# A change to a kernel

A Trainium2 kernel in raw Bass. Each change is traced through the code before it is run; then its result is given, and at the end why.

## The inputs

From the reference program:

~~~python
kernel_name = 'mk_gnn_resnorm_d4_gnn_r16_982e66'
~~~

The reference program's inputs, by name, type and shape:

~~~text
x: float32 [3125, 128]
src: int32 [103125]
dst: int32 [103125]
edge_type_3: int32 [103125]
L0_gnn_W: float32 [3, 128, 128]
L0_gnn_a_src: float32 [3, 128]
L0_gnn_a_dst: float32 [3, 128]
L0_gnn_b: float32 [3, 128]
L1_gnn_g_in: float32 [128]
L1_gnn_be_in: float32 [128]
L1_gnn_w1: float32 [128, 256]
L1_gnn_b1: float32 [256]
L1_gnn_g1: float32 [256]
L1_gnn_be1: float32 [256]
L1_gnn_w2: float32 [256, 128]
L1_gnn_b2: float32 [128]
L1_gnn_g2: float32 [128]
L1_gnn_be2: float32 [128]
L2_gnn_W: float32 [3, 128, 128]
L2_gnn_att_src: float32 [3, 4, 32]
L2_gnn_att_dst: float32 [3, 4, 32]
L2_gnn_bias: float32 [3, 128]
L2_gnn_rel_w: float32 [3]
L3_gnn_wq: float32 [128, 128]
L3_gnn_bq: float32 [128]
L3_gnn_wk: float32 [128, 128]
L3_gnn_bk: float32 [128]
L3_gnn_wv: float32 [128, 128]
L3_gnn_bv: float32 [128]
L3_gnn_wo: float32 [128, 128]
L3_gnn_bo: float32 [128]
L3_gnn_w1: float32 [128, 512]
L3_gnn_b1: float32 [512]
L3_gnn_w2: float32 [512, 128]
L3_gnn_b2: float32 [128]
L3_gnn_g1: float32 [128]
L3_gnn_be1: float32 [128]
L3_gnn_g2: float32 [128]
L3_gnn_be2: float32 [128]
~~~

## The kernel

This version passes the check below. Parts that the changes do not touch are left out, as marked.

~~~python
from contextlib import ExitStack
import concourse.bass as bass
from concourse import mybir
F32 = mybir.dt.float32
F16 = mybir.dt.float16
BF16 = mybir.dt.bfloat16
I32 = mybir.dt.int32
ALU = mybir.AluOpType
ACT = mybir.ActivationFunctionType
AX = mybir.AxisListType
N = 3125
P = 125
NB = N // P
D = 128
PAD = 128
E = 103125
CH = P
NCH = E // CH
R = 3
DG = 5
NG = N // DG
GW = R * NB * DG
GE = GW + 1
WIN = 3
# ... lines 25 to 37 left out
def ready_first(eng, *values):
    for value in values:
        eng.compute_val(value)
# ... lines 41 to 43 left out
        sb = lambda name, shape, dt: ctx.enter_context(nc.sbuf_tensor(name, shape, dt))
# ... lines 45 to 59 left out
        t1 = sb("t1", [P, NCH], F32)
# ... lines 61 to 70 left out
        loaded, iotas, own, mmout, mmin, wout, win_in, shared = (S("prep_" + n) for n in
            ("loaded", "iotas", "own", "mmout", "mmin", "wout", "win", "shared"))
# ... lines 73 to 93 left out
            def _(pool):
                pool.iota(ci[:], [[1, NCH]], channel_multiplier=0).then_inc(iotas, 1)
                pool.iota(gi[:], [[P, DG]], channel_multiplier=1).then_inc(iotas, 1)
                pool.iota(ti[:], [[GW, NG]], channel_multiplier=0).then_inc(iotas, 1)
                pool.iota(ki[:], [[1, GE]], channel_multiplier=0).then_inc(iotas, 1)
                pool.wait_ge(need_ready, 1)
                pool.partition_all_reduce(alln[:], big[:], P, bass.bass_isa.ReduceOp.max).then_inc(shared, 1)
# ... lines 101 to 147 left out
def count_edges(nc, K, S):
    OHS = 5
    SLOTS = 25
    STEPS = NCH // SLOTS
    with ExitStack() as ctx:
        sb = lambda name, shape, dt: ctx.enter_context(nc.sbuf_tensor(name, shape, dt))
# ... lines 154 to 260 left out
    loaded, cleared, made = S("const_loaded"), S("const_cleared"), S("const_made")
    with nc.Block() as block:
        @block.sync
        def _(sp):
            sp.dma_start(K.x[:], K.x_in.rearrange("(b p) f -> p b f", p=P)).then_inc(loaded, 16)
            sp.dma_start(K.cols[:], K.cols_in).then_inc(loaded, 16)
            sp.dma_start(K.wext[:, :, 0:D], K.w_in.rearrange("k f j -> f k j")).then_inc(loaded, 16)
            sp.wait_ge(loaded, 48)
        @block.gpsimd
        def _(pool):
            pool.memset(K.ident[:], 0.0).then_inc(cleared, 1)
            pool.memset(K.ident16[:], 0.0).then_inc(cleared, 1)
            pool.memset(K.zeros[:], 0.0).then_inc(made, 1)
            pool.wait_ge(cleared, 2)
            for m in (K.ident, K.ident16):
                pool.affine_select(out=m[:], in_=m[:], compare_op=ALU.not_equal, fill=1.0, base=0,
                                   pattern=[[-1, 128]], channel_multiplier=1).then_inc(made, 1)
# ... lines 278 to 280 left out
        sb = lambda name, shape, dt: ctx.enter_context(nc.sbuf_tensor(name, shape, dt))
# ... lines 282 to 306 left out
            def _(pe):
                for k in range(6):
                    pe.transpose(K.ps[:, k, 0:D], K.wext[:, k, 0:D], K.ident[:]).then_inc(turned, 1)
                pe.wait_ge(filled, 27)
                for k in range(6):
                    pe.wait_ge(moved, k + 1)
                    pe.matmul(K.ps[:, k, D:D + 8], wt[:, k], a[:, k], start=True, stop=True).then_inc(scored, 1)
@phase
def turn_to_columns(nc, K, S, tag, src, dst, bias=None, add=None):
# ... lines 316 to 318 left out
        def _(pe):
            for k in range(NB):
                pe.transpose(K.ps[:, k // 4, (k % 4) * P:(k % 4 + 1) * P], src[0:P, k, 0:D],
                             K.ident[0:P, 0:P]).then_inc(turned, 1)
# ... lines 323 to 328 left out
        def _(v):
            for bank in range(0, 7, 2):
                out, got = move(v, bank)
                v.tensor_scalar(out, got, 1.0 if bias is None else bias, None, ALU.mult if bias is None else ALU.add)
        @block.scalar
        def _(act):
            for bank in range(1, 7, 2):
                out, got = move(act, bank)
                act.activation(out, got, ACT.Identity, bias=0.0 if bias is None else bias)
@phase
def turn_to_rows(nc, K, S, tag, src, dst, residual=None):
# ... lines 340 to 342 left out
        def _(pe):
            for k in range(NB):
                pe.transpose(K.ps[0:P, k // 4, (k % 4) * D:(k % 4 + 1) * D], src[:, k * P:(k + 1) * P],
                             K.ident[:]).then_inc(turned, 1)
        @block.vector
        def _(v):
            for bank in range(7):
                v.wait_ge(turned, min(4 * bank + 4, NB))
                n = min(4, NB - 4 * bank)
                out = dst[0:P, 4 * bank:4 * bank + n, 0:D]
                got = K.ps[0:P, bank, 0:n * D].rearrange("p (b f) -> p b f", f=D)
                if residual is None:
                    v.tensor_copy(out, got)
                else:
                    v.tensor_tensor(out, got, residual[0:P, 4 * bank:4 * bank + n, 0:D], ALU.add)
@phase
def batch_norm(nc, K, S, tag, z, out, g=None, b=None, relu=False):
    with ExitStack() as ctx:
        sb = lambda name, shape, dt: ctx.enter_context(nc.sbuf_tensor(tag + name, shape, dt))
        st = sb("st", [D, 7, 6], F32)
        mv = sb("mv", [D, 2], F32)
        sc = sb("sc", [D, 2], F32)
        own, rstd = S(tag + "_own"), S(tag + "_rstd")
        with nc.Block() as block:
            @block.vector
            def _(v):
                link = Chain(v, own)
                for m in range(7):
                    ins = v.bn_stats(st[:, m], z[:, 500 * m:min(500 * m + 500, N)])
# ... lines 372 to 386 left out
            def _(act):
                act.wait_ge(own, 3)
                act.activation(mv[:, 1:2], mv[:, 1:2], ACT.Sqrt).then_inc(rstd, 1)
                act.wait_ge(own, 5 + (g is not None) + (b is not None))
                act.activation(out[:, 1700:N], z[:, 1700:N], ACT.Relu if relu else ACT.Identity,
                               bias=sc[:, 1:2], scale=sc[:, 0:1])
@phase
def layer_norm(nc, K, S, tag, x):
    with ExitStack() as ctx:
        sb = lambda name, shape, dt: ctx.enter_context(nc.sbuf_tensor(tag + name, shape, dt))
        st = sb("st", [P, NB, 6], F32)
        mv = sb("mv", [P, NB, 2], F32)
        own, rstd = S(tag + "_own"), S(tag + "_rstd")
        with nc.Block() as block:
            @block.vector
            def _(v):
                link = Chain(v, own)
                for k in range(NB):
                    ins = v.bn_stats(st[:, k], x[:, k])
                link(ins)
                for k in range(NB):
                    ins = v.bn_aggr(mv[:, k], st[:, k])
                link(ins)
                link(v.tensor_scalar(mv[:, :, 1], mv[:, :, 1], EPS, None, ALU.add))
                v.wait_ge(rstd, 1)
                link(v.reciprocal(mv[:, :, 1], mv[:, :, 1]))
                for k in range(NB):
                    v.tensor_scalar(x[:, k], x[:, k], mv[:, k, 0:1], mv[:, k, 1:2], ALU.subtract, ALU.mult)
            @block.scalar
            def _(act):
                act.wait_ge(own, 3)
                act.activation(mv[:, :, 1], mv[:, :, 1], ACT.Sqrt).then_inc(rstd, 1)
@phase
def scores(nc, K, S, tag, k, H, F, T):
    FH = D // H
    with ExitStack() as ctx:
        sb = lambda name, shape, dt: ctx.enter_context(nc.sbuf_tensor(tag + name, shape, dt))
# ... lines 424 to 438 stand in the diff
                for m in range(7):
                    w = min(500, N - 500 * m)
                    pe.matmul(K.ps[0:H, m, 0:w], K.wext[:, k, D + H:D + 2 * H], K.zT[:, 500 * m:500 * m + w],
                              start=True, stop=True).then_inc(adp, 1)
                for b in range(NB):
# ... lines 444 to 447 left out
                    pe.matmul(K.ps[0:P, b % 7, 0:W], K.zT[:, P * b:P * b + P], K.wext[:, k, 0:W],
                              start=True, stop=True).then_inc(proj, 1)
            @block.scalar
            def _(act):
                act.wait_ge(adz, 1)
                for m in range(7):
                    n = min(4, NB - 4 * m)
                    act.wait_ge(adp, m + 1)
                    act.activation(adr[:, 4 * m:4 * m + n, 0:P],
                                   K.ps[0:H, m, 0:n * P].rearrange("p (b c) -> p b c", c=P), ACT.Copy).then_inc(adt, 1)
                act.wait_ge(asr, 1)
                act.activation(u[:, 0], asg[:], ACT.Exp).then_inc(ur, 1)
# ... lines 460 to 479 stand in the diff
                sp.wait_ge(adt, 7)
                sp.dma_start(K.ad_rows[0:H], adr[:]).then_inc(adst, 16)
                sp.wait_ge(adst, 16)
            @block.vector
            def _(v):
                link = Chain(v, own)
                for b in range(NB):
                    v.wait_ge(proj, b + 1)
# ... lines 488 to 662 stand in the diff
        with nc.Block() as block:
            @block.vector
# ... lines 665 to 672 stand in the diff
                    v.reciprocal(K.dinv[:], K.dinv[:])
# ... lines 674 to 683 stand in the diff
        own = S(tag + "_own")
        with nc.Block() as block:
            @block.vector
            def _(v):
# ... lines 688 to 694 stand in the diff
                link(v.tensor_tensor(x4, x4, num[:, :, :, 0:32], ALU.add))
                v.scalar_tensor_tensor(K.x[:], K.rows[0:P, r * D:(r + 1) * D].unsqueeze(1).to_broadcast([P, NB, D]),
                                       wr, K.x[:], ALU.mult, ALU.add)
@phase
def relation_weights(nc, K, S):
    own, done = S("relw_own"), S("relw_exp")
    with ExitStack() as ctx:
        m = ctx.enter_context(nc.sbuf_tensor("relm", [128, 2], F32))
        with nc.Block() as block:
            @block.vector
            def _(v):
                link = Chain(v, own)
                link(v.tensor_copy(K.relw[:, 0:3], K.rows[:, ROW_RELW:ROW_RELW + 3]))
                link(v.tensor_reduce(m[:, 0:1], K.relw[:, 0:3], AX.X, ALU.max))
                link(v.tensor_scalar(K.relw[:, 0:3], K.relw[:, 0:3], m[:, 0:1], None, ALU.subtract))
                v.wait_ge(done, 1)
                link(v.tensor_reduce(m[:, 0:1], K.relw[:, 3:6], AX.X, ALU.add))
                link(v.reciprocal(m[:, 1:2], m[:, 0:1]))
                v.tensor_scalar(K.relw[:, 3:6], K.relw[:, 3:6], m[:, 1:2], None, ALU.mult)
            @block.scalar
            def _(act):
                act.wait_ge(own, 3)
                act.activation(K.relw[:, 3:6], K.relw[:, 0:3], ACT.Exp).then_inc(done, 1)
@phase
def split_parts(nc, K, S, tag, val, W, parts, scale=None):
    ready, part, rest = (S(tag + "_" + n) for n in ("ready", "part", "rest"))
    with nc.Block() as block:
        @block.vector
        def _(v):
            for q in range(5):
# ... lines 725 to 728 left out
                else:
                    v.sem_inc(ready, 1)
            for p in range(2):
                for q in range(5):
                    s = slice(5 * q, 5 * q + 5)
                    v.wait_ge(part, 5 * p + q + 1)
                    if p == 0:
                        v.wait_ge(ready, q + 1)
                    else:
                        v.wait_ge(rest, q + 1)
                    v.tensor_tensor(val[:, s], val[:, s], parts[:, s, p], ALU.subtract).then_inc(rest, 1)
        @block.scalar
        def _(act):
            for p in range(3):
                for q in range(5):
                    act.wait_ge(ready if p == 0 else rest, q + 1 if p == 0 else 5 * (p - 1) + q + 1)
                    act.activation(parts[:, 5 * q:5 * q + 5, p], val[:, 5 * q:5 * q + 5], ACT.Copy).then_inc(part, 1)
@phase
def gather_in(nc, K, S, tag, parts, dst):
    with ExitStack() as ctx:
        ct = ctx.enter_context(nc.sbuf_tensor(tag + "ct", [P, 5, 5, 5, PAD], F16))
        landed = [S(f"{tag}_landed{c}") for c in range(5)]
        used, drained = S(tag + "_used"), S(tag + "_drained")
        with nc.Block() as block:
            @block.sync
            def _(sp):
                with sp.Fori(0, 5) as g:
                    for c in range(5):
                        sp.wait_ge(used, 5 * g + c + 1)
                        sp.dma_start(ct[:, c], K.counts_all[:, bass.ds(5 * g, 5), 5 * c:5 * c + 5]).then_inc(landed[c], 16)
            @block.tensor
            def _(pe):
                pe.sem_inc(used, 5)
                with pe.Fori(0, 5) as g:
                    pe.wait_ge(drained, 5 * g + 5)
                    for c in range(5):
                        pe.wait_ge(landed[c], 16 * g + 16)
                        for j in range(5):
                            hi = 5 * c + j
                            for b in range(5):
                                for p in range(3):
                                    ins = pe.matmul(K.ps[:, b, 0:D], ct[:, c, b, j], parts[:, hi, p],
                                                    start=(hi == 0 and p == 0), stop=(hi == NB - 1 and p == 2))
                        ins.then_inc(used, 1)
            @block.vector
            def _(v):
                v.sem_inc(drained, 5)
                with v.Fori(0, 5) as g:
                    v.wait_ge(used, 5 * g + 10)
                    for b in range(5):
                        v.tensor_scalar(dst[:, bass.ds(5 * g + b, 1)].rearrange("p a f -> p (a f)"), K.ps[0:P, b, 0:D],
                                        K.dinv[:, bass.ds(5 * g + b, 1)], None, ALU.mult).then_inc(drained, 1)
@phase
def gather_out(nc, K, S, tag, parts, W, dst):
    with ExitStack() as ctx:
        sb = lambda name, shape, dt: ctx.enter_context(nc.sbuf_tensor(tag + name, shape, dt))
        ct = sb("ct", [P, 5, 5, 5, PAD], F16)
        cT = sb("cT", [128, 5, 5, PAD], F16)
        landed = [S(f"{tag}_landed{c}") for c in range(5)]
        turned, moved_v, moved_a, used, drained, cleared = (S(tag + "_" + n) for n in
                                                ("turned", "movedv", "moveda", "used", "drained", "cleared"))
        T16 = K.ps[:].bitcast(F16)
        with nc.Block() as block:
            @block.sync
            def _(sp):
                with sp.Fori(0, 5) as c:
                    for g in range(5):
                        sp.wait_ge(turned, 25 * c + 5 * g + 5)
                        sp.dma_start(ct[:, g], K.counts_all[:, 5 * g:5 * g + 5, bass.ds(5 * c, 5)]).then_inc(landed[g], 16)
# ... lines 798 to 800 left out
            def _(pe):
# ... lines 802 to 804 left out
                with pe.Fori(0, 5) as c:
                    for n in range(26):
                        if n < 25:
# ... lines 808 to 815 left out
                            for b in range(5):
                                ins = pe.transpose(T16[:, 5 + n % 3, b * PAD:b * PAD + P], ct[:, g, b, j],
                                                   K.ident16[0:P, 0:P])
                            ins.then_inc(turned, 1)
                        if n >= 1:
# ... lines 821 to 825 left out
                            for b in range(5):
                                for p in range(3):
                                    ins = pe.matmul(K.ps[:, j, 0:W], cT[0:P, m % 5, b], parts[:, 5 * g + b, p],
# ... lines 829 to 851 left out
            def _(act):
                act.wait_ge(cleared, 1)
                act.sem_inc(moved_a, 12)
                with act.Fori(0, 5) as c:
                    for n in range(1, 25, 2):
                        move(act, c, n, lambda o, i: act.activation(o, i, ACT.Copy), moved_a)
@phase
def linear_columns(nc, K, S, tag, outs):
    done, taken_a, taken_v = S(tag + "_done"), S(tag + "_takena"), S(tag + "_takenv")
    steps = [(o, m) for o in outs for m in range(7)]
    on_act = [o[3] is not None or (o[4] is None and m % 2 == 1) for o, m in steps]
    with nc.Block() as block:
        @block.tensor
        def _(pe):
            for n, ((dst, terms, bias, func, add), m) in enumerate(steps):
                if n >= 8:
                    a = on_act[n - 8]
                    pe.wait_ge(taken_a if a else taken_v, sum(x == a for x in on_act[:n - 7]))
                w = min(500, N - 500 * m)
                for i, (wt, src) in enumerate(terms):
                    ins = pe.matmul(K.ps[:, n % 8, 0:w], wt, src[:, 500 * m:500 * m + w], start=(i == 0),
                                    stop=(i == len(terms) - 1))
                ins.then_inc(done, 1)
        @block.scalar
        def _(act):
            for n, ((dst, terms, bias, func, add), m) in enumerate(steps):
                if on_act[n]:
                    w = min(500, N - 500 * m)
                    act.wait_ge(done, n + 1)
                    act.activation(dst[:, 500 * m:500 * m + w], K.ps[:, n % 8, 0:w], func or ACT.Identity,
                                   bias=bias).then_inc(taken_a, 1)
        @block.vector
        def _(v):
            for n, ((dst, terms, bias, func, add), m) in enumerate(steps):
                if not on_act[n]:
# ... lines 887 to 889 left out
                    if add is None:
                        v.tensor_scalar(dst[:, s], K.ps[:, n % 8, 0:w], bias, None, ALU.add).then_inc(taken_v, 1)
# ... lines 892 to 895 left out
def linear_rows(nc, K, S, tag, terms, W, dst, bias=None):
    done, taken = S(tag + "_done"), S(tag + "_taken")
    with nc.Block() as block:
        @block.tensor
        def _(pe):
            for b in range(NB):
                if b >= 8:
                    pe.wait_ge(taken, b - 7)
                for i, (src, wt) in enumerate(terms):
                    ins = pe.matmul(K.ps[0:P, b % 8, 0:W], src[:, P * b:P * b + P], wt, start=(i == 0),
                                    stop=(i == len(terms) - 1))
                ins.then_inc(done, 1)
        @block.vector
        def _(v):
            for b in range(NB):
                v.wait_ge(done, b + 1)
                if bias is None:
                    v.tensor_copy(dst[:, b, 0:W], K.ps[0:P, b % 8, 0:W]).then_inc(taken, 1)
                else:
                    v.tensor_tensor(dst[:, b, 0:W], K.ps[0:P, b % 8, 0:W], bias, ALU.add).then_inc(taken, 1)
@phase
def load(nc, K, S, tag, pairs):
    landed = S(tag + "_landed")
    with nc.Block() as block:
        @block.sync
        def _(sp):
            for dst, src in pairs:
                sp.dma_start(dst, src).then_inc(landed, 16)
            sp.wait_ge(landed, 16 * len(pairs))
@phase
def head_attention(nc, K, S, tag, qkv, ks, att):
    H, DH = 8, 16
    with ExitStack() as ctx:
        sb = lambda name, shape, dt: ctx.enter_context(nc.sbuf_tensor(tag + name, shape, dt))
# ... lines 930 to 933 left out
        own, mult, red, pown, edone = (S(tag + "_" + n) for n in ("own", "mult", "red", "pown", "exp"))
# ... lines 935 to 937 left out
        with nc.Block() as block:
            @block.vector
            def _(v):
# ... lines 941 to 945 left out
                for b in range(NB):
                    if b >= 2:
                        v.wait_ge(red, b - 1)
                    v.tensor_tensor(pr[:, b % 2], q[:, b].unsqueeze(2).to_broadcast([P, H, H, DH]),
                                    k[:, b].unsqueeze(1).to_broadcast([P, H, H, DH]), ALU.mult).then_inc(mult, 1)
                    v.wait_ge(mult, b + 1)
                    v.tensor_reduce(s[:, b], pr[:, b % 2], AX.X, ALU.add).then_inc(red, 1)
                v.wait_ge(red, NB)
                link(v.tensor_reduce(m[:], s[:], AX.X, ALU.max))
                link(v.tensor_tensor(s[:], s[:], m[:].unsqueeze(3).to_broadcast([P, NB, H, H]), ALU.subtract))
                v.wait_ge(edone, 1)
                link(v.tensor_reduce(m[:], s[:], AX.X, ALU.add))
                link(v.reciprocal(m[:], m[:]))
                link(v.tensor_tensor(s[:], s[:], m[:].unsqueeze(3).to_broadcast([P, NB, H, H]), ALU.mult))
                for b in range(NB):
                    v.wait_ge(red, NB + max(b - 1, 0))
                    prb = pr[:, b % 2].rearrange("p h g d -> p (h g d)").rearrange("p (h d g) -> p h d g", h=H, d=DH)
                    v.tensor_tensor(prb, s[:, b].unsqueeze(2).to_broadcast([P, H, DH, H]),
                                    vT[:, b].unsqueeze(1).to_broadcast([P, H, DH, H]), ALU.mult).then_inc(mult, 1)
                    v.wait_ge(mult, NB + b + 1)
                    v.tensor_reduce(att[:, b].rearrange("p (h d) -> p h d", h=H), prb, AX.X, ALU.add).then_inc(red, 1)
            @block.scalar
            def _(act):
# ... lines 969 to 974 stand in the diff
for _name, _n in COLS:
    COL[_name] = NCOL
    NCOL += _n
ROW_RELW = 3 * D
ROW_QKV = 3 * D + 3
# ... lines 980 to 982 left out
def build(nc, args, out):
    K, T = Names(), Names()
    K.src_t, K.dst_t, K.typ_t, K.dst_n = (args[n] for n in ("src_t", "dst_t", "typ_t", "dst_n"))
    K.x_in, K.w_in, K.cols_in, K.rows_in = (args[n] for n in ("x_in", "w_in", "cols_in", "rows_in"))
    K.w1_in, K.w2_in, K.wq_in, K.wk_in = (args[n] for n in ("w1_in", "w2_in", "wq_in", "wk_in"))
    K.wv_in, K.wo_in, K.fw1_in, K.fw2_in = (args[n] for n in ("wv_in", "wo_in", "fw1_in", "fw2_in"))
    with ExitStack() as ctx:
        sb = lambda name, shape, dt: ctx.enter_context(nc.sbuf_tensor(name, shape, dt))
        S = lambda name: ctx.enter_context(nc.semaphore(name))
        col = lambda name, i=0: K.cols[:, COL[name] + i:COL[name] + i + 1]
        K.ps = ctx.enter_context(nc.psum_tensor("ps", [128, 8, 512], F32))
        K.counts = nc.dram_tensor("counts", [R, P, NB, NB, PAD], F16)
        K.counts_all = nc.dram_tensor("counts_all", [P, NB, NB, PAD], F16)
        K.chunk_range = nc.dram_tensor("chunk_range", [2, NCH], F32)
        K.first_chunk = nc.dram_tensor("first_chunk", [NG], I32)
        K.ad_rows = nc.dram_tensor("ad_rows", [4, NB, PAD], F32)
        K.x = sb("x", [P, NB, D], F32)
        K.zT = sb("zT", [D, N], F32)
        K.wext = sb("wext", [D, 6, D + 8], F32)
        K.cols = sb("cols", [D, NCOL], F32)
        K.rows = sb("rows", [128, NROW], F32)
        K.relw = sb("relw", [128, 6], F32)
        K.ident = sb("ident", [128, 128], F32)
# ... lines 1006 to 1011 stand in the diff
            score_weights(nc, K)
            relation_weights(nc, K)
            with ExitStack() as c2:
                sb2 = lambda name, shape, dt: c2.enter_context(nc.sbuf_tensor(name, shape, dt))
                K.key_lo = sb2("key_lo", [P, NCH], F32)
                K.key_col = sb2("key_col", [P, NCH], F32)
                K.group_base = sb2("group_base", [P, NG], F32)
                K.iota_col = sb2("iota_col", [P, GE], F16)
                K.window = sb2("window", [1, NG], I32)
# ... lines 1021 to 1044 stand in the diff
            layer_norm(nc, K, "ln0", K.x)
        with nc.cleanup_on_exit(), ExitStack() as c2:
            sb2 = lambda name, shape, dt: c2.enter_context(nc.sbuf_tensor(name, shape, dt))
            z = sb2("z1", [P, NB, D], F32)
            parts = sb2("parts1", [P, NB, 3, D], BF16)
# ... lines 1050 to 1054 left out
            turn_to_columns(nc, K, "t1", K.x, K.zT)
            batch_norm(nc, K, "b1", K.zT, K.zT, col("g_in"), col("be_in"))
            turn_to_rows(nc, K, "r1", K.zT, z)
            split_parts(nc, K, "p1", z, D, parts, scale=K.dinv)
            gather_in(nc, K, "c1", parts, z)
# ... lines 1060 to 1064 left out
            split_parts(nc, K, "p2", z, D, parts, scale=K.dinv)
            gather_in(nc, K, "c2", parts, z)
            turn_to_columns(nc, K, "t3", z, K.zT, bias=col("b2"))
            batch_norm(nc, K, "b3", K.zT, K.zT, col("g2"), col("be2"), relu=True)
            turn_to_rows(nc, K, "r2", K.zT, K.x, residual=K.x)
            layer_norm(nc, K, "ln1", K.x)
        turn_to_columns(nc, K, "t4", K.x, K.zT)
# ... lines 1072 to 1078 stand in the diff
            sb2 = lambda name, shape, dt: c2.enter_context(nc.sbuf_tensor(name, shape, dt))
            att = sb2("att3", [P, NB, D], F32)
            with ExitStack() as c3:
                sb3 = lambda name, shape, dt: c3.enter_context(nc.sbuf_tensor(name, shape, dt))
                wqkv = sb3("wqkv", [D, 3 * D], F32)
                qkv = sb3("qkv", [P, NB, 3 * D], F32)
                ks = sb3("ks", [P, NB, D + 1], F32)
                load(nc, K, "wqkv", [(wqkv[:, i * D:(i + 1) * D], w) for i, w in enumerate((K.wq_in, K.wk_in, K.wv_in))])
                linear_rows(nc, K, "l3", [(K.zT, wqkv[:])], 3 * D, qkv, K.rows[0:P, ROW_QKV:NROW])
                with nc.sbuf_tensor("parts3", [P, NB, 3, D + 1], BF16) as parts:
                    key_values(nc, K, qkv, ks)
                    split_parts(nc, K, "p3", ks, D + 1, parts)
                    gather_out(nc, K, "c3", parts, D + 1, ks)
                head_attention(nc, K, "h3", qkv, ks, att)
            with ExitStack() as c3:
                sb3 = lambda name, shape, dt: c3.enter_context(nc.sbuf_tensor(name, shape, dt))
# ... lines 1095 to 1113 left out
            def _(sp):
                sp.dma_start(out.rearrange("(b p) f -> p b f", p=P), K.x[:]).then_inc(stored, 16)
                sp.wait_ge(stored, 16)
# ... lines 1117 to 1120 left out
        def _(v):
            v.tensor_copy(ks[:, :, 0:D], qkv[:, :, D:2 * D])
        @block.gpsimd
        def _(pool):
            pool.memset(ks[:, :, D:D + 1], 1.0)
# ... lines 1126 to 1158 left out
~~~

## The check

Each version is built for the chip and then run in the instruction-level simulator with its race detector on. The run must end, and the outputs must be finite and agree with the reference within bounds. A version can fail by a data race, a semaphore race, a deadlock, NaN or inf, wrong values, a read of memory that it has not written, or a refusal by the build. The simulator fills memory that was never written with NaN and refuses most reads of bytes that still belong to an earlier tile. The race detector takes semaphore waits and drains, with what follows from them, as order. Queue order serves between TensorE's matmuls and transposes, except in the row-tile case below; on another engine it does not order a compute instruction's write after an earlier compute instruction's read, whatever the distance. It also counts as data races, when nothing orders them, two engines on one PSUM bank and 32-partition quadrant, reads included; two matmuls from different row tiles of one tiling mode into one bank and quadrant; and two Pool instructions in which different Q7 cores both read or both write the same 16 partitions, the cores being counted from each operand's start partition. A wait on an engine's compute instruction covers its earlier compute instructions. Most reads of SBUF or PSUM bytes last written under another tensor's name are refused, padding included.

## Change 1, to the kernel above

~~~diff
--- before.py
+++ after.py
@@ -424,15 +424,17 @@
         hx = sb("hx", [P, NB, D + 8], F32)
         val = sb("val", [P, NB, H, 2, F], F32)
         adr = sb("adr", [H, NB, PAD], F32)
-        gmax = sb("gmax", [P, 2, H], F32)
+        gmax = sb("gmax", [P, 2, H + 1], F32)
         asg = sb("asg", [P, NB, H], F32)
-        u = sb("u", [P, 2, NB, H], F32)
+        u = sb("u", [P, 4, NB, H], F32)
         t = sb("t", [P, NB, H], F32)
-        tm = sb("tm", [P, 2, NB, H], F32)
+        tm = sb("tm", [P, NB, H, 2], F32)
+        sv = sb("sv", [P, 2], F32)
         (proj, projv, adp, adt, adz, adst, own, mx, mxr, asr, ur, tr, part, rest, vals_ready) = (
             S(tag + "_" + n) for n in ("proj", "projv", "adp", "adt", "adz", "adst", "own", "mx", "mxr", "asr",
                                        "ur", "tr", "part", "rest", "vals"))
         W = D + 2 * H
+        parts = T.mv[:, :, 0:4 * H * F].rearrange("p b (h c f) -> p b h c f", h=H, c=2)
         with nc.Block() as block:
             @block.tensor
             def _(pe):
@@ -460,20 +462,16 @@
                 act.activation(u[:, 1], asg[:], ACT.Exp, scale=0.2).then_inc(ur, 1)
                 act.wait_ge(tr, 2)
                 act.activation(T.c[:], tm[:], ACT.Exp).then_inc(ur, 1)
-                for p in range(3):
+                for p in range(2):
                     for q in range(5):
-                        if p == 0:
-                            act.wait_ge(vals_ready, q + 1)
-                        else:
-                            act.wait_ge(rest, 5 * (p - 1) + q + 1)
-                        act.activation(T.mv[:, 5 * q:5 * q + 5, 0:6 * H * F]
-                                       .rearrange("p b (h c f) -> p b h c f", h=H, c=3)[:, :, :, p],
+                        act.wait_ge(rest if p else vals_ready, q + 1)
+                        act.activation(parts[:, 5 * q:5 * q + 5, :, p],
                                        val[:, 5 * q:5 * q + 5].rearrange("p b h a f -> p b h (a f)"),
                                        ACT.Copy).then_inc(part, 1)
             @block.gpsimd
             def _(pool):
                 pool.memset(adr[:], 0.0).then_inc(adz, 1)
-                pool.wait_ge(mx, 1)
+                pool.wait_ge(mx, 2)
                 pool.partition_all_reduce(gmax[:, 1], gmax[:, 0], P, bass.bass_isa.ReduceOp.max).then_inc(mxr, 1)
             @block.sync
             def _(sp):
@@ -488,175 +486,148 @@
                     v.tensor_copy(hx[:, b, 0:W], K.ps[0:P, b % 7, 0:W]).then_inc(projv, 1)
                 v.wait_ge(projv, NB)
                 a_s, a_d = hx[:, :, D:D + H], hx[:, :, D + H:D + 2 * H]
-                v.tensor_reduce(gmax[:, 0], a_s.rearrange("p b h -> p h b"), AX.X, ALU.max).then_inc(mx, 1)
+                v.tensor_reduce(gmax[:, 0, 0:H], a_s.rearrange("p b h -> p h b"), AX.X, ALU.max).then_inc(mx, 1)
+                v.tensor_reduce(gmax[:, 0, H:H + 1], hx[:, :, 0:D], AX.XY, ALU.max,
+                                apply_absolute_value=True).then_inc(mx, 1)
                 link(v.tensor_scalar(T.thr[:, 0], a_s, -1.0, None, ALU.mult))
                 link(v.tensor_scalar(T.thr[:, 1], a_s, -STEEP, None, ALU.mult))
                 v.wait_ge(mxr, 1)
-                G = gmax[:, 1].unsqueeze(1).to_broadcast([P, NB, H])
+                G = gmax[:, 1, 0:H].unsqueeze(1).to_broadcast([P, NB, H])
                 v.tensor_tensor(asg[:], a_s, G, ALU.subtract).then_inc(asr, 1)
                 link(v.tensor_tensor(t[:], a_d, G, ALU.add))
-                v.tensor_scalar(tm[:, 0], t[:], 0.8, 0.0, ALU.mult, ALU.min).then_inc(tr, 1)
-                v.tensor_scalar(tm[:, 1], t[:], -0.8, 0.0, ALU.mult, ALU.min).then_inc(tr, 1)
+                v.tensor_scalar(tm[:, :, :, 1], t[:], 0.8, 0.0, ALU.mult, ALU.min).then_inc(tr, 1)
+                v.tensor_scalar(tm[:, :, :, 0], t[:], -0.8, 0.0, ALU.mult, ALU.min).then_inc(tr, 1)
+                link(v.tensor_scalar(T.top[:], gmax[:, 1, H:H + 1], TINY, None, ALU.max))
+                link(v.reciprocal(sv[:, 0:1], T.top[:]))
+                link(v.tensor_scalar(sv[:, 1:2], sv[:, 0:1], TOP, None, ALU.mult))
                 v.wait_ge(ur, 2)
+                link(v.tensor_scalar(u[:, 2:4], u[:, 0:2], sv[:, 1:2], None, ALU.mult))
                 if F > FH + 1:
                     link(v.memset(val[:, :, :, 0, F - 1:F], 1.0))
                     link(v.memset(val[:, :, :, 1, F - 1:F], -1.0))
-                link(v.tensor_copy(val[:, :, :, 0, FH:FH + 1], u[:, 1].unsqueeze(3)))
-                link(v.tensor_scalar(val[:, :, :, 1, FH:FH + 1], u[:, 0].unsqueeze(3), -1.0, None, ALU.mult))
+                link(v.tensor_scalar(val[:, :, :, 0, FH:FH + 1], u[:, 1].unsqueeze(3), TOP, None, ALU.mult))
+                link(v.tensor_scalar(val[:, :, :, 1, FH:FH + 1], u[:, 0].unsqueeze(3), -TOP, None, ALU.mult))
                 for q in range(5):
                     s = slice(5 * q, 5 * q + 5)
                     h4 = hx[:, s, 0:D].rearrange("p b (h f) -> p b h f", h=H)
                     ub = lambda i: u[:, i, s].unsqueeze(3).to_broadcast([P, 5, H, FH])
-                    link(v.tensor_tensor(val[:, s, :, 0, 0:FH], h4, ub(1), ALU.mult))
-                    link(v.scalar_tensor_tensor(val[:, s, :, 1, 0:FH], h4, -1.0, ub(0), ALU.mult, ALU.mult))
-                    v.sem_inc(vals_ready, 1)
-                for p in range(2):
-                    for q in range(5):
-                        s = slice(5 * q, 5 * q + 5)
-                        v.wait_ge(part, 5 * p + q + 1)
-                        if p == 1:
-                            v.wait_ge(rest, q + 1)
-                        vv = val[:, s].rearrange("p b h a f -> p b h (a f)")
-                        v.tensor_tensor(vv, vv, T.mv[:, s, 0:6 * H * F]
-                                        .rearrange("p b (h c f) -> p b h c f", h=H, c=3)[:, :, :, p],
-                                        ALU.subtract).then_inc(rest, 1)
-                for c in range(3):
+                    v.tensor_tensor(val[:, s, :, 0, 0:FH], h4, ub(3), ALU.mult).then_inc(own, 1)
+                    v.scalar_tensor_tensor(val[:, s, :, 1, 0:FH], h4, -1.0, ub(2), ALU.mult,
+                                           ALU.mult).then_inc(vals_ready, 1)
+                for q in range(5):
+                    s = slice(5 * q, 5 * q + 5)
+                    v.wait_ge(part, q + 1)
+                    vv = val[:, s].rearrange("p b h a f -> p b h (a f)")
+                    v.tensor_tensor(vv, vv, parts[:, s, :, 0], ALU.subtract).then_inc(rest, 1)
+                for c in range(2):
                     v.wait_ge(part, 5 * c + 5)
-                    v.tensor_scalar(T.mv[:, :, (6 + c) * H * F:(7 + c) * H * F].rearrange("p b (h f) -> p b h f", h=H),
-                                    T.mv[:, :, 0:6 * H * F]
-                                    .rearrange("p b (h c a f) -> p b h c a f", h=H, c=3, a=2)[:, :, :, c, 1],
+                    v.tensor_scalar(T.mv[:, :, (4 + c) * H * F:(5 + c) * H * F].rearrange("p b (h f) -> p b h f", h=H),
+                                    parts[:, :, :, c].rearrange("p b h (a f) -> p b h a f", a=2)[:, :, :, 1],
                                     -1.0, None, ALU.mult)
 @phase
-def attention(nc, K, S, tag, counts, H, F, T):
-    L = 9 * H * F
-    G5 = NB // 5
+def attention(nc, K, S, tag, counts, H, F, T, degree=False):
     HF = H * F
-    on_act = [h for h in range(H) if h % 2 == 1]
+    by_act = lambda j: list(range(H - (2 + (j + 1) % 2), H)) if H > 1 else []
+    masks = [sum(len(by_act(i)) for i in range(j)) for j in range(6)]
     with ExitStack() as ctx:
         sb = lambda name, shape, dt: ctx.enter_context(nc.sbuf_tensor(tag + name, shape, dt))
-        ct = sb("ct", [P, 2, 5, 5, PAD], F16)
+        ct = sb("ct", [P, 5, 5, 5, PAD], F16)
         ad = sb("ad", [P, 2, H, 5 * PAD], F32)
         sel = sb("sel", [P, 5, H, 5, PAD], F16)
-        msk = sb("msk", [P, 5, 2, 5, PAD], F16)
-        cs = sb("cs", [P, 5, 5, PAD], F16)
-        vs = sb("vs", [P, 5, L], BF16)
-        tmp = sb("tmp", [P, 2, HF], F32)
-        landed, ad_landed, masked, copied, valued, used, drained, own, mready = (
-            S(tag + "_" + n) for n in ("landed", "adl", "masked", "copied", "valued", "used", "drained", "own", "mready"))
+        msk = sb("msk", [P, 5, 3 if H > 1 else 1, 5, PAD], F16)
+        tmp = sb("tmp", [P, 2 * HF], F32)
+        landed = [S(f"{tag}_landed{c}") for c in range(5)]
+        ad_landed, masked, used, drained, own, mready = (
+            S(tag + "_" + n) for n in ("adl", "masked", "used", "drained", "own", "mready"))
         with nc.Block() as block:
             @block.sync
             def _(sp):
-                sp.sem_inc(landed, 16)
                 sp.sem_inc(ad_landed, 16)
                 with sp.Fori(0, 5) as g:
                     slot, first = sp.snap(g % 2), sp.snap(5 * g)
-                    made, had = sp.snap(25 * g + 5), sp.snap(16 * g + 16)
+                    made, had = sp.snap(25 * g + 20), sp.snap(16 * g + 16)
                     ready_first(sp, slot, first, made, had)
-                    sp.wait_ge(masked, made)
+                    sp.wait_ge(used, made)
                     sp.wait_ge(ad_landed, had)
                     sp.dma_start(ad[:, bass.ds(slot, 1)].rearrange("p a h d -> p (a h) d"),
                                  K.ad_rows[0:H, bass.ds(first, 5)].rearrange("h b d -> h (b d)").partition_broadcast(P)
                                  ).then_inc(ad_landed, 16)
-                    with sp.Fori(0, 5) as c:
-                        made, had = sp.snap(25 * g + 5 * c + 5), sp.snap(80 * g + 16 * c + 16)
-                        cslot, hi = sp.snap((g + c) % 2), sp.snap(5 * c)
-                        ready_first(sp, made, had, cslot, hi)
-                        sp.wait_ge(masked, made)
-                        sp.wait_ge(copied, made)
-                        sp.wait_ge(landed, had)
-                        sp.dma_start(ct[:, bass.ds(cslot, 1)].rearrange("p a b h d -> p (a b) h d"),
-                                     counts[:, bass.ds(first, 5), bass.ds(hi, 5)]).then_inc(landed, 16)
-            @block.vector
-            def _(v):
-                v.sem_inc(masked, 10)
-                v.sem_inc(drained, 1)
+                    for c in range(5):
+                        sp.wait_ge(used, 25 * g + 5 * c + 5)
+                        sp.dma_start(ct[:, c], counts[:, bass.ds(first, 5), 5 * c:5 * c + 5]).then_inc(landed[c], 16)
+            @block.vector
+            def _(v):
+                v.sem_inc(drained, 5)
                 with v.Fori(0, 5) as g:
-                    with v.Fori(0, 5) as c:
+                    for c in range(5):
                         v.wait_ge(ad_landed, 16 * g + 32)
-                        v.wait_ge(landed, 80 * g + 16 * c + 32)
-                        tile = ct[:, bass.ds((g + c) % 2, 1)].rearrange("p a b h d -> p (a b) h d")
+                        v.wait_ge(landed[c], 16 * g + 16)
                         for j in range(5):
-                            v.wait_ge(used, 25 * g + 5 * c + j + 1)
-                            for h in range(H):
-                                if h in on_act:
-                                    continue
-                                thr = T.thr[:, 0, bass.ds(5 * c + j, 1), h:h + 1].rearrange("p a b -> p (a b)")
+                            n = len(by_act(j))
+                            v.wait_ge(used, 25 * g + 5 * c + j + 21)
+                            for h in range(H - n):
                                 ins = v.scalar_tensor_tensor(
                                     sel[:, j, h], ad[:, bass.ds(g % 2, 1), h].rearrange("p a (b d) -> p (a b) d", d=PAD),
-                                    thr, tile[:, :, j], ALU.is_lt, ALU.mult)
-                            for n, h in enumerate(on_act):
-                                v.wait_ge(mready, len(on_act) * (25 * g + 5 * c + j) + n + 1)
-                                ins = v.tensor_tensor(sel[:, j, h], msk[:, j, n], tile[:, :, j], ALU.mult)
+                                    T.thr[:, 0, 5 * c + j, h:h + 1], ct[:, c, :, j], ALU.is_lt, ALU.mult)
+                            if n:
+                                v.wait_ge(mready, masks[5] * (5 * g + c) + masks[j + 1])
+                                ins = v.tensor_tensor(sel[:, j, H - n:H], msk[:, j, 0:n],
+                                                      ct[:, c, :, j].unsqueeze(1).to_broadcast([P, n, 5, PAD]), ALU.mult)
                             ins.then_inc(masked, 1)
-                    v.wait_ge(used, 25 * g + 30)
+                    v.wait_ge(used, 25 * g + 50)
                     for b in range(5):
-                        acc = K.ps[0:P, b, 0:2 * HF].rearrange("p (h a f) -> p h a f", h=H, a=2)
-                        cb = lambda i, n: T.c[:, i, bass.ds(5 * g + b, 1)].rearrange("p b h -> p (b h)").unsqueeze(2) \
-                            .to_broadcast([P, H, n])
-                        t0, t1 = (tmp[:, i].rearrange("p (h f) -> p h f", h=H) for i in (0, 1))
-                        n = F - (F > D + 1)
-                        v.tensor_tensor(t0[:, :, 0:n], acc[:, :, 0, 0:n], cb(1, n), ALU.mult).then_inc(own, 1)
-                        v.tensor_tensor(t1[:, :, 0:n], acc[:, :, 1, 0:n], cb(0, n), ALU.mult).then_inc(own, 1)
-                        if F > D + 1:
-                            v.tensor_copy(t0[:, :, F - 1:F], acc[:, :, 0, F - 1:F]).then_inc(own, 1)
-                            v.tensor_copy(t1[:, :, F - 1:F], acc[:, :, 1, F - 1:F]).then_inc(own, 1)
-                        q = 5 if F > D + 1 else 3
-                        v.wait_ge(own, 5 * q * g + q * b + q - 1)
-                        v.tensor_tensor(T.num[:, bass.ds(5 * g + b, 1)].rearrange("p b h f -> p (b h) f"), t0, t1,
-                                        ALU.add).then_inc(own, 1)
-                        v.wait_ge(own, 5 * q * g + q * b + q)
-                    v.sem_inc(drained, 1)
+                        t4 = tmp[:].rearrange("p (h a f) -> p h a f", h=H, a=2)
+                        acc = K.ps[0:P, b, 0:2 * HF].rearrange("p (x f) -> p x f", f=F)
+                        cb = T.c[:, bass.ds(5 * g + b, 1)].rearrange("p b h a -> p (b h a)").unsqueeze(2) \
+                            .to_broadcast([P, 2 * H, F])
+                        if degree:
+                            v.tensor_copy(K.dinv[:, bass.ds(5 * g + b, 1)], acc[:, 0, F - 1:F])
+                            v.tensor_copy(K.dinv2[:, bass.ds(5 * g + b, 1)], acc[:, 1, F - 1:F]).then_inc(own, 1)
+                        v.tensor_tensor(tmp[:].rearrange("p (x f) -> p x f", f=F), acc, cb, ALU.mult).then_inc(drained, 1)
+                        v.wait_ge(drained, 5 * g + b + 6)
+                        v.tensor_tensor(T.num[:, bass.ds(5 * g + b, 1)].rearrange("p b h f -> p (b h) f"),
+                                        t4[:, :, 0], t4[:, :, 1], ALU.add).then_inc(own, 1)
+                        v.wait_ge(own, (1 + degree) * (5 * g + b + 1))
             @block.scalar
             def _(act):
-                act.sem_inc(copied, 10)
-                with act.Fori(0, 5) as g:
-                    with act.Fori(0, 5) as c:
-                        act.wait_ge(ad_landed, 16 * g + 32)
-                        act.wait_ge(landed, 80 * g + 16 * c + 32)
-                        tile = ct[:, bass.ds((g + c) % 2, 1)].rearrange("p a b h d -> p (a b) h d")
-                        for j in range(5):
-                            act.wait_ge(masked, 25 * g + 5 * c + j + 1 + 5)
-                            for n, h in enumerate(on_act):
-                                thr = T.thr[:, 1, bass.ds(5 * c + j, 1), h:h + 1].rearrange("p a b -> p (a b)")
-                                act.activation(msk[:, j, n], ad[:, bass.ds(g % 2, 1), h]
-                                               .rearrange("p a (b d) -> p (a b) d", d=PAD),
-                                               ACT.Sigmoid, bias=thr, scale=-STEEP).then_inc(mready, 1)
-                            act.wait_ge(used, 25 * g + 5 * c + j + 1)
-                            act.activation(cs[:, j], tile[:, :, j], ACT.Copy).then_inc(copied, 1)
-            @block.gpsimd
-            def _(pool):
-                with pool.Fori(0, 5) as g:
-                    with pool.Fori(0, 5) as c:
-                        for j in range(5):
-                            pool.wait_ge(used, 25 * g + 5 * c + j + 1)
-                            pool.tensor_copy(vs[:, j].bitcast(F32).unsqueeze(1),
-                                             T.mv[:, bass.ds(5 * c + j, 1)].bitcast(F32)).then_inc(valued, 1)
+                if H > 1:
+                    with act.Fori(0, 5) as g:
+                        for c in range(5):
+                            act.wait_ge(ad_landed, 16 * g + 32)
+                            for j in range(5):
+                                act.wait_ge(used, 25 * g + 5 * c + j + 21)
+                                act.wait_ge(ad_landed, 32)
+                                for n, h in enumerate(by_act(j)):
+                                    act.activation(msk[:, j, n], ad[:, bass.ds(g % 2, 1), h]
+                                                   .rearrange("p a (b d) -> p (a b) d", d=PAD),
+                                                   ACT.Sigmoid, bias=T.thr[:, 1, 5 * c + j, h:h + 1],
+                                                   scale=-STEEP).then_inc(mready, 1)
             @block.tensor
             def _(pe):
-                pe.sem_inc(used, 5)
+                pe.sem_inc(used, 25)
                 with pe.Fori(0, 5) as g:
-                    pe.wait_ge(drained, g + 1)
                     for b in range(5):
+                        pe.wait_ge(drained, 5 * g + b + 1)
                         pe.matmul(K.ps[:, b, :], K.zeros[:, 0:128], K.zeros[:], start=True, stop=True)
-                    with pe.Fori(0, 5) as c:
+                    for c in range(5):
+                        pe.wait_ge(landed[c], 16 * g + 16)
                         for j in range(5):
-                            pe.wait_ge(masked, 25 * g + 5 * c + j + 1 + 10)
-                            pe.wait_ge(copied, 25 * g + 5 * c + j + 1 + 10)
-                            pe.wait_ge(valued, 25 * g + 5 * c + j + 1)
+                            pe.wait_ge(masked, 25 * g + 5 * c + j + 1)
+                            vs = T.mv[:, 5 * c + j]
                             for b in range(5):
                                 for h in range(H):
-                                    for p in range(3):
+                                    for p in range(2):
                                         pe.matmul(K.ps[:, b, 2 * h * F:2 * (h + 1) * F], sel[:, j, h, b],
-                                                  vs[:, j, (h * 3 + p) * 2 * F:(h * 3 + p + 1) * 2 * F],
+                                                  vs[:, (h * 2 + p) * 2 * F:(h * 2 + p + 1) * 2 * F],
                                                   start=False, stop=False, skip_group_check=True)
-                                for p in range(3):
+                                for p in range(2):
                                     ins = pe.matmul(K.ps[:, b, 0:2 * HF].rearrange("p (h a f) -> p h a f", h=H, a=2)[:, :, 1],
-                                                    cs[:, j, b],
-                                                    vs[:, j, (6 + p) * HF:(7 + p) * HF].rearrange("p (h f) -> p h f", h=H),
+                                                    ct[:, c, b, j],
+                                                    vs[:, (4 + p) * HF:(5 + p) * HF].rearrange("p (h f) -> p h f", h=H),
                                                     start=False, stop=False, skip_group_check=True)
                             ins.then_inc(used, 1)
 @phase
-def gat_normalise(nc, K, S, tag, num, z, degree):
+def gat_normalise(nc, K, S, tag, num, top, z, degree):
     with ExitStack() as ctx:
         rden = ctx.enter_context(nc.sbuf_tensor(tag + "rden", [P, NB], F32))
         own, root = S(tag + "_own"), S(tag + "_root")
@@ -665,8 +636,10 @@
             def _(v):
                 link = Chain(v, own)
                 if degree:
-                    link(v.tensor_scalar(K.dinv[:], num[:, :, 0, D + 1], 1.0, None, ALU.max))
+                    link(v.tensor_tensor(K.dinv[:], K.dinv[:], K.dinv2[:], ALU.add))
+                    link(v.tensor_scalar(K.dinv[:], K.dinv[:], 1.0, None, ALU.max))
                 link(v.reciprocal(rden[:], num[:, :, 0, D]))
+                link(v.tensor_scalar(rden[:], rden[:], top[:], None, ALU.mult))
                 v.tensor_tensor(z[0:P], num[:, :, 0, 0:D], rden[:].unsqueeze(2).to_broadcast([P, NB, D]), ALU.mult)
                 if degree:
                     v.wait_ge(root, 1)
@@ -674,10 +647,10 @@
             @block.scalar
             def _(act):
                 if degree:
-                    act.wait_ge(own, 1)
+                    act.wait_ge(own, 2)
                     act.activation(K.dinv[:], K.dinv[:], ACT.Sqrt).then_inc(root, 1)
 @phase
-def relation_sum(nc, K, S, tag, num, r):
+def relation_sum(nc, K, S, tag, num, top, r):
     with ExitStack() as ctx:
         sb = lambda name, shape, dt: ctx.enter_context(nc.sbuf_tensor(tag + name, shape, dt))
         rden = sb("rden", [P, NB, 4], F32)
@@ -688,7 +661,7 @@
                 link = Chain(v, own)
                 wr = K.relw[0:P, 3 + r:4 + r]
                 link(v.reciprocal(rden[:], num[:, :, :, 32]))
-                link(v.tensor_scalar(rden[:], rden[:], wr, None, ALU.mult))
+                link(v.tensor_scalar(rden[:], rden[:], wr, top[:], ALU.mult, ALU.mult))
                 link(v.tensor_tensor(num[:, :, :, 0:32], num[:, :, :, 0:32],
                                      rden[:].unsqueeze(3).to_broadcast([P, NB, 4, 32]), ALU.mult))
                 x4 = K.x[:].rearrange("p b (h f) -> p b h f", h=4)
@@ -969,6 +942,8 @@
                 act.wait_ge(own, 6)
                 act.activation(s[:], s[:], ACT.Exp).then_inc(edone, 1)
 STEEP = 1.0e8
+TOP = 16384.0
+TINY = 1e-30
 COLS = [("a", 6), ("att", 6), ("b0", 3), ("g_in", 1), ("be_in", 1), ("b1", 2), ("g1", 2), ("be1", 2), ("b2", 1),
         ("g2", 1), ("be2", 1), ("bo", 1), ("fb1", 4), ("fb2", 1), ("fg1", 1), ("fbe1", 1), ("fg2", 1), ("fbe2", 1)]
 COL, NCOL = {}, 0
@@ -1006,6 +981,7 @@
         K.ident16 = sb("ident16", [128, 128], F16)
         K.zeros = sb("zeros", [P, 512], BF16)
         K.dinv = sb("dinv", [P, NB], F32)
+        K.dinv2 = sb("dinv2", [P, NB], F32)
         with nc.cleanup_on_exit():
             load_constants(nc, K)
             load(nc, K, "rows", [(K.rows[:], K.rows_in.partition_broadcast(128))])
@@ -1021,24 +997,25 @@
                 K.wide = sb2("wide", [1, 1], I32)
                 prepare_edges(nc, K)
                 count_edges(nc, K)
-        def gat(tag, k, H, F, counts, finish):
+        def gat(tag, k, H, F, counts, finish, degree=False):
             with ExitStack() as c3:
                 sb3 = lambda name, shape, dt: c3.enter_context(nc.sbuf_tensor(tag + name, shape, dt))
-                T.mv = sb3("mv", [P, NB, 9 * H * F], BF16)
+                T.mv = sb3("mv", [P, NB, 6 * H * F], F16)
+                T.top = sb3("top", [P, 1], F32)
                 T.thr = sb3("thr", [P, 2, NB, H], F32)
-                T.c = sb3("c", [P, 2, NB, H], F32)
+                T.c = sb3("c", [P, NB, H, 2], F32)
                 scores(nc, K, tag + "s", k, H, F, T)
                 T.num = sb3("num", [P, NB, H, F], F32)
-                attention(nc, K, tag + "a", counts, H, F, T)
+                attention(nc, K, tag + "a", counts, H, F, T, degree)
                 finish()
         turn_to_columns(nc, K, "t0", K.x, K.zT)
         for l in range(3):
             tag = f"g{l}"
             def finish():
-                gat_normalise(nc, K, tag + "n", T.num, K.z, l == 0)
+                gat_normalise(nc, K, tag + "n", T.num, T.top, K.z, l == 0)
                 turn_to_columns(nc, K, tag + "t", K.z, K.zT, bias=col("b0", l))
             with nc.cleanup_on_exit(), nc.sbuf_tensor(tag + "z", [P, NB, D], F32) as K.z:
-                gat(tag, l, 1, D + 2, K.counts_all, finish)
+                gat(tag, l, 1, D + 2, K.counts_all, finish, degree=(l == 0))
                 batch_norm(nc, K, tag + "b", K.zT, K.zT, relu=True)
         with nc.cleanup_on_exit():
             turn_to_rows(nc, K, "r0", K.zT, K.x, residual=K.x)
@@ -1072,7 +1049,7 @@
         for r in range(R):
             tag = f"r{r}"
             with nc.cleanup_on_exit():
-                gat(tag, 3 + r, 4, 33, K.counts[r], lambda: relation_sum(nc, K, tag + "n", T.num, r))
+                gat(tag, 3 + r, 4, 33, K.counts[r], lambda: relation_sum(nc, K, tag + "n", T.num, T.top, r))
         layer_norm(nc, K, "ln2", K.x)
         turn_to_columns(nc, K, "t5", K.x, K.zT)
         with ExitStack() as c2:
~~~

### Trace

1. Hunks in order.
 - `scores` buffers: `gmax` gains a column, `u` goes from 2 to 4 slices, `tm` becomes [P,NB,H,2], `sv` is new, and `parts` is a two-part view of `T.mv`.
 - `scores` ACT and Pool: two split passes instead of three; Pool waits `mx` 2.
 - `scores` vector: abs-max reduce, scaling by TOP/top, new `own`, `vals_ready` and `rest` increments, two negated tails.
 - `attention`: `ct` gets five slots with `landed[c]`; `cs`, `vs` and the Pool block go; PE reads `ct` and `T.mv`; new counts for `used`, `drained`, `masked`, `mready` and `own`.
 - `gat_normalise` and `relation_sum`: take `top`; degree is `dinv + dinv2`.
 - `gat`: `T.mv` is F16 [P,NB,6HF]; `T.top` and `K.dinv2` are new.

2. Reduction and scale. The two `mx` increments are both vector's, and `pool.wait_ge(mx, 2)` takes both, so all H+1 columns of `gmax[:, 0]` are written before the all-reduce. `hx[:, :, 0:D]` is ready by `v.wait_ge(projv, NB)`. `T.top`, `sv[:, 0:1]` and `sv[:, 1:2]` each go through `link`. `Chain` is left out, but the use in `relation_weights` shows it counting `own`. `u[:, 2:4]` is computed after `v.wait_ge(ur, 2)`, and ACT's first two `ur` increments are `u[:, 0]` and `u[:, 1]`. These operands are legal: [P,1] fp32 scalars and SBUF tensors.

3. Do the bare `then_inc(own, 1)` on the `val` writes upset the chain? No `link` follows them in `scores`, so no later chain wait can be met by them.

4. Split. Vector q=0 raises `vals_ready` to 1 on the second `val` write; that wait covers the first write and the earlier columns FH and F-1. ACT p=0,q=0 writes `parts[:, 0:5, :, 0]`, `part`=1. Vector then passes `v.wait_ge(part, 1)`, subtracts in place, `rest`=1; ACT p=1,q=0 waits `rest` 1. Last trip: `part`=10. The tails wait 5 and 10, so c=1 reads after all second parts. Shapes: [P,5,H,2F] both sides; tail [P,NB,H,F]. Columns 0:4HF and 4HF:6HF fill `T.mv` exactly.

5. Could fp16 overflow? `asg` is at most 0, so `u` is at most 1; |h|/top is at most about 1, and the value at most about 16384, below fp16's limit of 65504. Two 11-bit parts leave about 2^-22 relative error, and the small end has absolute steps near 2^-24 against 2^14. The bf16 exponent range is lost, so a row whose relevant `u0` were below about e^-26 would vanish; ordinary scores lie far from there. Numerator carries TOP/top and denominator TOP; the ratio lacks a factor top, which `rden * top` restores in both finishers. `relation_sum` passes two fp32 pointer scalars, and the Trainium skill's VectorE page requires only that two such scalars share a dtype.

6. Coefficient order. Formerly a=0 used `cb(1)` = exp(min(-0.8t,0)); now `tm[..., 0]` holds -0.8 and `tm[..., 1]` 0.8. The flattened (h a) of `T.c` matches the bank layout `2 * h * F`. The swap is consistent.

7. Ring of `sel` and `msk`. Let s=25g+5c+j; `used` starts at 25. Vector waits s+21. For s=0..4 that is 21..25, met at start; s=5 waits 26, PE's step 0 done; s=124 waits 145, step 119 done, the last user of the same j. ACT waits the same count before rewriting `msk[:, j]`; step s-5 of PE followed vector's `masked`, hence vector's read of `msk`. `masked` has no seed, and PE waits s+1. The increment sits on the step's last vector write and covers the others.

8. `mready`. For H=4, `by_act` gives 3,2,3,2,3, so `masks`=[0,3,5,8,10,13]. First trip j=0 waits 3; g=4,c=4,j=4 waits 13*24+13=325 = 13*25 issued. Is 325 too large for a semaphore? The older `landed` was waited at 416, so it is within what has run. Sub-slices [P,n,5,PAD] agree, and ACT heads H-n..H-1 match `sel[:, j, H - n:H]`.

9. `ct` slots. The DMA into `ct[:, c]` for g waits `used` 25g+5c+5. At g=0 at most 25, met. At g=1,c=0: 30, so steps 0..4 of g=0 are done, the only earlier readers (vector and PE). `landed[c]` has one DMA in flight, 16g+16 each. PE waits `landed[c]` itself. PE's removed `copied` and `valued` waits guarded `cs` and `vs`, which no longer exist; `T.mv` and `ct` take over as operands, and nothing writes `T.mv` in this phase.

10. `ad` slots. DMA g waits `used` 25g+20: at g=2, 70, meaning step 44 done, so group 0 (steps 0..24) has no readers left. `ad_landed` is seeded 16 and each consumer waits 16g+32. ACT's extra `act.wait_ge(ad_landed, 32)` is already satisfied by its preceding wait, so it neither blocks nor admits anything early.

11. PSUM. Vector drains after `used` 25g+50 = all 25 steps of g. PE's zero matmul into bank b waits `drained` 5g+b+1: seed 5 covers g=0; g=1,b=0 waits 6, raised by the multiply that reads bank 0, and it covers the earlier `dinv` copies from that bank. While vector reads bank 1, PE touches bank 0: different banks, hence no collision under the skill's PSUM page. Products into bank b come only after all five zero matmuls, which set the written bits over 512 columns, so `start=False` adds.

12. `tmp` and `own`. Multiply: `drained` 5g+b+6 equals seed plus own ordinal. With degree, two `own` increments per b, waited as 2(5g+b+1); without, 1(5g+b+1). So the next write of `tmp` follows the add. Degree is acc a=0 sum(sel) plus a=1 sum(count-sel) = count, all 25 columns of `K.dinv2` written at l=0 before the only read. ACT's sqrt waits `own` 2, after the max; `rden` work does not touch `dinv`.

13. Progress. The `ad` DMA for g+1 needs only steps 0..19 of g, the `ct` slots behind it in sync's order need that and their own old users, and vector's drain needs g finished. No cycle shows. Pool's absence leaves no waiter.

14. Space at H=4: `mv` -19800, `ct` +19200, `cs` -6400, `vs` -11880, `msk` +6400 bytes: a net fall. At H=1 it falls too.

15. Weighing. No fault was found. The riskiest new access is PE reading `ct` in place while sync refills it, closed by `sp.wait_ge(used, 25 * g + 5 * c + 5)`. What remains open is the builder's view of `apply_absolute_value` and fp16's range. The forecast is a pass.

Verdict before the run: it passes the check (chance of passing: 85 in 100).

### Result

The version passed the check.

## Why change 1 passed

A near version failed with a data race:

~~~text
PsumBankConflict: PSUM bank conflict (core 0): DVE READ(ps) and the earlier PE WRITE(ps) both use PSUM bank 0, partitions 0-31, and nothing orders them: the earlier instruction is PE instruction #2450 and engine DVE is only synchronized with PE instructions through #2449.
Prior Instruction I-4484 :  PE Matmult wait:S[g0a_drained]>=R[PE_tmp_4481] out=[dt.float32@ps_set:[[4096, 128], [1, 512]]] in=[dt.bfloat16@zeros_set:[[512, 125], [1, 512]], dt.bfloat16@zeros_set:[[512, 125], [1, 128]]] start_tensor_calc=True stop_tensor_calc=True tile_size=(128, 128) tile_position=(0, 0) 
[cut]
~~~

From that version to this one:

~~~diff
--- before.py
+++ after.py
@@ -581,9 +581,9 @@
                         cb = T.c[:, bass.ds(5 * g + b, 1)].rearrange("p b h a -> p (b h a)").unsqueeze(2) \
                             .to_broadcast([P, 2 * H, F])
-                        v.tensor_tensor(tmp[:].rearrange("p (x f) -> p x f", f=F), acc, cb, ALU.mult).then_inc(drained, 1)
-                        v.wait_ge(drained, 5 * g + b + 6)
                         if degree:
                             v.tensor_copy(K.dinv[:, bass.ds(5 * g + b, 1)], acc[:, 0, F - 1:F])
                             v.tensor_copy(K.dinv2[:, bass.ds(5 * g + b, 1)], acc[:, 1, F - 1:F]).then_inc(own, 1)
+                        v.tensor_tensor(tmp[:].rearrange("p (x f) -> p x f", f=F), acc, cb, ALU.mult).then_inc(drained, 1)
+                        v.wait_ge(drained, 5 * g + b + 6)
                         v.tensor_tensor(T.num[:, bass.ds(5 * g + b, 1)].rearrange("p b h f -> p (b h) f"),
                                         t4[:, :, 0], t4[:, :, 1], ALU.add).then_inc(own, 1)
@@ -597,4 +597,5 @@
                             for j in range(5):
                                 act.wait_ge(used, 25 * g + 5 * c + j + 21)
+                                act.wait_ge(ad_landed, 32)
                                 for n, h in enumerate(by_act(j)):
                                     act.activation(msk[:, j, n], ad[:, bass.ds(g % 2, 1), h]
~~~

The easiest place to break was the handover of PSUM banks from vector to PE in `attention`. For the next group, PE clears bank b with `pe.matmul(K.ps[:, b, :], K.zeros[:, 0:128], K.zeros[:], start=True, stop=True)` after only `pe.wait_ge(drained, 5 * g + b + 1)`. With `degree`, vector reads each bank three times: twice by `v.tensor_copy` into `K.dinv` and `K.dinv2`, once by the multiply into `tmp`.

Here the copies stand before the multiply, and `.then_inc(drained, 1)` is on the multiply, the last read. The check's rule that a wait on an engine's compute instruction covers its earlier compute instructions then protects all three.

In the near version the multiply released the bank first and the copies read `acc` afterwards. The message fits: the prior instruction is the zero matmul I-4484 waiting on `g0a_drained`, the bank is 0, and the tag is the first layer, which is called with `degree=(l == 0)`. The DVE reader's own line is cut from the message, but in the near version the two copies are the only reads of a bank that vector makes between that bank's release and its next wait on `used`. The other line that differs, `act.wait_ge(ad_landed, 32)`, is already met by ACT's earlier wait and orders neither vector nor PE, so the move of the copies is what removes the fault.

The deciding rule, two engines on one bank and 32-partition quadrant with nothing ordering them, comes from the check and the message; the Trainium skill's PSUM page gives the same collision as a hardware error. No run shows this version on a chip.

The trace in hindsight. The forecast was right. Step 11 decided it: `drained` is "raised by the multiply that reads bank 0, and it covers the earlier `dinv` copies". That is the order the near version lacked.



Recounted: 13*24+13 = 325, the old `landed` wait of 416, `used` 145 at s=124 and the sizes in step 14 all hold.

The pass settles two doubts of step 15 for the build and the test's inputs: `apply_absolute_value` is accepted, and fp16 with TOP stays within the bounds. Steps 2, 3 and 12 rest on `Chain`, which is left out; step 5's remark on ordinary scores is a guess about the inputs.

To carry over. When a change adds a read of a PSUM bank that another engine will overwrite, check that the semaphore increment releasing the bank sits on the last read in program order or on a later compute instruction of the reading engine, not on an earlier one.
